# A change to a kernel

A Trainium2 kernel in raw Bass. Each change is traced through the code before it is run; then its result is given, and at the end why.

## The inputs

From the reference program:

~~~python
kernel_name = 'mk_dlrm_tower_d1_rec_r8_35d7d6'
~~~

The reference program's inputs, by name, type and shape:

~~~text
r_dense_t: float32 [512, 256]
ids: int32 [512, 26]
tbl_0: float32 [1000, 64]
tbl_1: float32 [1000, 64]
tbl_2: float32 [1000, 64]
tbl_3: float32 [1000, 64]
tbl_4: float32 [125000, 64]
tbl_5: float32 [1250, 64]
tbl_6: float32 [12500, 64]
tbl_7: float32 [12500, 64]
tbl_8: float32 [1250, 64]
tbl_9: float32 [1250, 64]
tbl_10: float32 [1000, 64]
tbl_11: float32 [125000, 64]
tbl_12: float32 [12500, 64]
tbl_13: float32 [1000, 64]
tbl_14: float32 [1250, 64]
tbl_15: float32 [1250, 64]
tbl_16: float32 [1250, 64]
tbl_17: float32 [125000, 64]
tbl_18: float32 [12500, 64]
tbl_19: float32 [1000, 64]
tbl_20: float32 [1250, 64]
tbl_21: float32 [1250, 64]
tbl_22: float32 [12500, 64]
tbl_23: float32 [1000, 64]
tbl_24: float32 [12500, 64]
tbl_25: float32 [12500, 64]
W_top1: float32 [768, 512]
b_top1: float32 [512]
W_top2: float32 [512, 256]
b_top2: float32 [256]
W_top3: float32 [256, 1]
L0_rec_Wd: float32 [128, 256]
L0_rec_gd: float32 [128]
L0_rec_bd: float32 [128]
L0_rec_Ws: float32 [128, 64]
L0_rec_gs: float32 [128]
L0_rec_bs: float32 [128]
L0_rec_Wsi: float32 [32, 26]
L0_rec_gsi: float32 [32]
L0_rec_bsi: float32 [32]
L0_rec_Wl: float32 [512, 528]
L0_rec_gl: float32 [512]
L0_rec_bl: float32 [512]
~~~

## The kernel

This version passes the check below. Parts that the changes do not touch are left out, as marked.

~~~python
from contextlib import ExitStack
import concourse.bass as bass
import numpy as np
from concourse import mybir
P = 128
BATCH, N_SPARSE, D_SPARSE, D_DENSE = 512, 26, 64, 256
E, PROJ, MAXD, DIMS_IN_USE = 128, 32, 512, 384
H1, H2 = 512, 256
EPS = 1e-5
QUARTERS = 4
QB = BATCH // QUARTERS
UNITS = 8
UB = QB // UNITS
TILES = QB * N_SPARSE // P
PERIOD = TILES // 2
BLOCK = 4
GROUPS = QB // BLOCK
CW = PROJ + 2
BT = BLOCK * PROJ
BW = BT + BLOCK + 1
HALVES = 2
HB = UB // BLOCK // HALVES
KD = D_DENSE // P
KZ = DIMS_IN_USE // P
KTOP = KZ + KD
K1, K2 = H1 // P, H2 // P
XROWS = 2 * PROJ + 2
PAIR_TILES = 6
HALFP = PROJ // 2
def chunk_pairs():
    need = [-(-(UB * N_SPARSE * (u + 1)) // (2 * P)) for u in range(UNITS)]
    return [(a, b) for a, b in zip([0] + need[:-1], need)]
# ... lines 33 to 36 left out
        lo, hi = UB * u, UB * (u + 1)
# ... lines 38 to 45 left out
CHUNKS = chunk_pairs()
MIX, MIX_COLS = segments()
def pair_rows():
    rows = []
    for kt in range(PAIR_TILES):
        for k in range(P):
            if kt < 4:
                rows.append((k % PROJ, 4 * kt + k // PROJ))
            else:
                rows.append((HALFP + k % HALFP, HALFP + 8 * (kt - 4) + k // HALFP))
    return rows
def tower(nc, tables, ids, bases, eye, ws, wmix, gs, bs, dense, wd, gd, bd, wl, wlx, gpq, bpq, fold, foldx, xscale,
          w1, b1, w2, b2, w3, gl, bl, out):
    f32, i32 = mybir.dt.float32, mybir.dt.int32
    ALU, ACT, AX = mybir.AluOpType, mybir.ActivationFunctionType, mybir.AxisListType
    scratch = nc.dram_tensor("pairs_scratch", (CW, PROJ, BLOCK, GROUPS), f32, kind="Internal").ap()
    ctx = ExitStack()
    with ctx:
        def sb(name, shape, dt=f32):
            return ctx.enter_context(nc.sbuf_tensor(name, shape, dt))
        def bank(name):
            return ctx.enter_context(nc.psum_tensor(name, [P, 512], f32))
        def sem(name):
            return ctx.enter_context(nc.semaphore(name))
# ... lines 70 to 72 left out
        eye_sb = sb("eye_sb", [P, P])
        emb = sb("emb", [P, TILES, D_SPARSE])
        embT = sb("embT", [P, 2, 2 * P])
        ws_sb = sb("ws_sb", [P, E])
        ws_mean = sb("ws_mean", [P, 1])
        sq1 = sb("sq1", [P, 2, 4, E])
        ss1 = sb("ss1", [P, 2, 4])
        std1 = sb("std1", [P, 2, 4])
        rstd1 = sb("rstd1", [P, 2, 4])
        yn = sb("yn", [P, TILES, E])
        mix_sb = sb("mix_sb", [P, MIX_COLS // PROJ, PROJ])
        mix_mean = sb("mix_mean", [P, MIX_COLS // PROJ])
        gs_sb = sb("gs_sb", [E, 1])
        bs_rep = sb("bs_rep", [N_SPARSE, E])
        shift = sb("shift", [E, PROJ])
# ... lines 88 to 93 left out
        crossed = sb("crossed", [P, BW, GROUPS])
        pairsT = sb("pairsT", [P, PAIR_TILES, QB])
        extraT = sb("extraT", [P, QB])
        dense_sb = sb("dense_sb", [P, KD, BATCH])
        wd_sb = sb("wd_sb", [P, KD, E])
        gd_sb = sb("gd_sb", [E, 1])
        bd_sb = sb("bd_sb", [E, 1])
        xstat = sb("xstat", [P, QUARTERS, 6])
        xmv = sb("xmv", [P, QUARTERS, 2])
        xstd = sb("xstd", [P, QUARTERS])
        xrstd = sb("xrstd", [P, QUARTERS])
        xn = sb("xn", [P, QUARTERS, E])
        xT = sb("xT", [E, QUARTERS, BLOCK, GROUPS])
        sx = sb("sx", [1, BATCH])
        ones = sb("ones", [P, 1])
        eps = sb("eps", [P, 1])
        wl_sb = sb("wl_sb", [P, PAIR_TILES, MAXD])
# ... lines 111 to 133 left out
        h2 = sb("h2", [P, K2, QB])
        y_all = sb("y_all", [1, QUARTERS, QB])
        pT = bank("pT")
        pY = ctx.enter_context(nc.psum_tensor("pY", [P, 2, 4, E], f32))
        pA = [bank("pA0"), bank("pA1")]
        pZ = [bank("pZ0"), bank("pZ1")]
        pW = bank("pW")
        ids_in = sem("ids_in")
        ws_in = sem("ws_in")
        dense_in = sem("dense_in")
        mix_in = sem("mix_in")
# ... lines 145 to 147 left out
        consts_ready = sem("consts_ready")
        ws_steps = sem("ws_steps")
        mix_steps = sem("mix_steps")
        x_projected = sem("x_projected")
        x_stats = sem("x_stats")
        x_std = sem("x_std")
        x_rstd = sem("x_rstd")
        x_normed = sem("x_normed")
        x_transposed = sem("x_transposed")
        x_ready = sem("x_ready")
        shift_made = sem("shift_made")
        shift_ready = sem("shift_ready")
        sx_made = sem("sx_made")
        sx_ready = sem("sx_ready")
# ... lines 162 to 175 left out
        yn_ready = sem("yn_ready")
# ... lines 177 to 183 left out
        t_ready = sem("t_ready")
        cross_done = sem("cross_done")
        cross_copied = sem("cross_copied")
        pairs_out = sem("pairs_out")
        pairs_in = sem("pairs_in")
        linked = sem("linked")
        link_stats = sem("link_stats")
        link_mean = sem("link_mean")
# ... lines 192 to 203 left out
        def after(eng, semaphore, value):
            if not (isinstance(value, int) and value <= 0):
                eng.wait_ge(semaphore, value)
        def quarters(eng, step, last_lag):
            for s in range(UNITS):
                step(0, s)
            with eng.Fori(1, QUARTERS) as i:
                for s in range(UNITS):
                    step(i, s)
            for s in range(last_lag + 1):
                step(QUARTERS, s)
        def unit(i, s, lag):
            q, u = (i, s - lag) if s >= lag else (i - 1, s - lag + UNITS)
            if isinstance(i, int) and (q < 0 or q >= QUARTERS):
                return None
            return q, u
        def quarter_step(i, s, at):
            return s == at and not (isinstance(i, int) and i == 0)
        LAG_Y, LAG_YN, LAG_A, LAG_Y2, LAG_T, LAG_Z = 1, 2, 2, 3, 4, 5
        SLOT_LINK, SLOT_TOP = 6, 7
        block = ctx.enter_context(nc.Block())
        @block.gpsimd
        def _(pool):
# ... lines 227 to 237 left out
        def _(sp):
            sp.dma_start(ids_sb[:, :], ids).then_inc(ids_in, 16)
            sp.dma_start(bases_sb[:, :], bases).then_inc(ids_in, 16)
            sp.dma_start(ws_sb[:, :], ws).then_inc(ws_in, 16)
            sp.dma_start(eye_sb[:, :], eye).then_inc(ws_in, 16)
            sp.dma_start(dense_sb[:, :, :], dense).then_inc(dense_in, 16)
            sp.dma_start(wd_sb[:, :, :], wd).then_inc(dense_in, 16)
            sp.dma_start(gd_sb[:, :], gd).then_inc(dense_in, 16)
            sp.dma_start(bd_sb[:, :], bd).then_inc(dense_in, 16)
            sp.dma_start(mix_sb[:, :, :], wmix).then_inc(mix_in, 16)
            sp.dma_start(gs_sb[:, :], gs).then_inc(mix_in, 16)
            sp.dma_start(bs_rep[:, :], bs.broadcast_to([N_SPARSE, E])).then_inc(mix_in, 16)
            sp.dma_start(wl_sb[:, :, :], wl).then_inc(wl_in, 16)
            sp.dma_start(wlx_sb[:, :], wlx).then_inc(wl_in, 16)
            sp.dma_start(gpq_sb[:, :, :], gpq).then_inc(wl_in, 16)
# ... lines 253 to 260 left out
            sp.dma_start(w3_sb[:, :], w3).then_inc(top_in, 16)
            sp.dma_start(gl_sb[:, :], gl).then_inc(top_in, 16)
            sp.dma_start(bl_sb[:, :], bl).then_inc(top_in, 16)
            sp.wait_ge(sx_ready, 1)
            sp.wait_ge(consts_ready, 1)
            def store_pairs(q):
                sp.wait_ge(cross_copied, HALVES * UNITS * (q + 1))
                for b4 in range(BLOCK):
                    sp.dma_start(scratch[0:PROJ, :, b4, :].rearrange("c p g -> p c g"),
                                 crossed[PROJ * b4:PROJ * (b4 + 1), PROJ * b4:PROJ * (b4 + 1), :]
                                 ).then_inc(pairs_out, 16)
                    sp.dma_start(scratch[PROJ:CW, :, b4, :].rearrange("c p g -> p c g"),
                                 crossed[PROJ * b4:PROJ * (b4 + 1), BT + b4:BW:BLOCK - b4, :]).then_inc(pairs_out, 16)
            def load_pairs(q):
                sp.wait_ge(pairs_out, 32 * BLOCK * (q + 1))
                rows = scratch.rearrange("c p b g -> c p (b g)")
                sp.dma_start(pairsT[:, 0:4, :],
                             rows[0:HALFP].rearrange("(t c) p b -> (c p) t b", t=4)).then_inc(pairs_in, 16)
                for t in range(2):
                    c0 = HALFP + 8 * t
                    sp.dma_start(pairsT[:, 4 + t, :], rows[c0:c0 + 8, HALFP:PROJ, :]).then_inc(pairs_in, 16)
                sp.dma_start(extraT[0:2 * PROJ, :],
                             rows[PROJ:CW].rearrange("c p b -> (c p) b")).then_inc(pairs_in, 16)
                sp.wait_ge(sx_ready, 1)
                sp.dma_start(extraT[2 * PROJ:2 * PROJ + 1, :], sx[0:1, bass.ts(q, QB)]).then_inc(pairs_in, 16)
            store_pairs(0)
            load_pairs(0)
            with sp.Fori(1, QUARTERS) as q:
                sp.wait_ge(pairs_in, 80 * q)
                store_pairs(q)
                sp.wait_ge(sx_ready, 1)
                sp.wait_ge(linked, q)
                load_pairs(q)
            sp.wait_ge(pW_free, QUARTERS + 1)
            sp.dma_start(out, y_all[:, :, :]).then_inc(y_out, 16)
            sp.wait_ge(y_out, 16)
        @block.tensor
        def _(pe):
            def prepare():
                pe.wait_ge(dense_in, 64)
                for t in range(QUARTERS):
                    for k in range(KD):
                        mm = nc.tensor.matmul(pW[:, E * t:E * (t + 1)], dense_sb[:, k, P * t:P * (t + 1)],
                                              wd_sb[:, k, :], start=k == 0, stop=k == KD - 1)
                mm.then_inc(x_projected, 1)
                pe.wait_ge(x_normed, 1)
                pe.wait_ge(ws_in, 32)
                for t in range(QUARTERS):
                    mm = nc.tensor.transpose(pA[0][:, P * t:P * (t + 1)], xn[:, t, :], eye_sb[:, :])
                mm.then_inc(x_transposed, 1)
            def prepare_mix():
                pe.wait_ge(mix_steps, 3)
                nc.tensor.matmul(pW[:, 0:PROJ], bs_rep[:, :], mix_sb[0:N_SPARSE, 0, :],
                                 start=True, stop=True).then_inc(shift_made, 1)
                pe.wait_ge(shift_ready, 1)
                pe.wait_ge(x_ready, 1)
                nc.tensor.matmul(pW[0:1, :], ones[:, :], xT[:, :, :, :].rearrange("e q b g -> e (q b g)"),
                                 start=True, stop=True).then_inc(sx_made, 1)
            def prepare_link():
                pe.wait_ge(fold_ready, 1)
                pe.wait_ge(sx_ready, 1)
                for k in range(PAIR_TILES):
                    nc.tensor.matmul(pW[0:XROWS, :], fold_sb[:, k, :], wl_sb[:, k, :], start=k == 0, stop=False)
                nc.tensor.matmul(pW[0:XROWS, :], foldx_sb[:, :], wlx_sb[:, :],
                                 start=False, stop=True).then_inc(wx_made, 1)
# ... lines 326 to 342 left out
            def stage_y(q, u):
                n = UNITS * q + u
                lo, hi = CHUNKS[u]
                pe.wait_ge(embT_ready, n + 1)
                after(pe, yn_ready, n)
                for j in range(hi - lo):
                    for t in range(2):
                        rows = slice(D_SPARSE * t, D_SPARSE * (t + 1))
                        mm = nc.tensor.matmul(pY[:, t, j, :], embT[rows, u % 2, P * j:P * (j + 1)], ws_sb[rows, :],
                                              start=True, stop=True)
                mm.then_inc(projected, 1)
            def stage_a(q, u):
                n = UNITS * q + u
                pe.wait_ge(yn_ready, n + 1)
                after(pe, y2_ready, n - 1)
                segs = MIX[u % len(MIX)]
                for t, first, count, col in segs:
                    tile = PERIOD * (u // len(MIX)) + t
                    mm = nc.tensor.matmul(
                        pA[u % 2][:, PROJ * first:PROJ * (first + count)], yn[:, tile, :],
                        mix_sb[:, col // PROJ:col // PROJ + count, :].rearrange("p b c -> p (b c)"),
                        start=t == segs[0][0], stop=t == segs[-1][0], skip_group_check=True)
                mm.then_inc(mixed, 1)
            def stage_z(q, u):
                n = UNITS * q + u
                pe.wait_ge(t_ready, n + 1)
                pe.wait_ge(x_placed, n + 1)
                for h in range(HALVES):
                    after(pe, cross_copied, HALVES * (n - 1) + h + 1)
                    for j in range(HB):
                        block_tx = tx[:, u % 2, HB * h + j]
                        mm = nc.tensor.matmul(pZ[h][:, BW * j:BW * (j + 1)], block_tx[:, 0:BT],
                                              block_tx, start=True, stop=True)
                    mm.then_inc(cross_done, 1)
            def link(q):
                pe.wait_ge(pairs_in, 80 * (q + 1))
                pe.wait_ge(pW_free, q + 1)
                for k in range(PAIR_TILES):
                    nc.tensor.matmul(pW[:, :], pairsT[:, k, :], wl_sb[:, k, :], start=k == 0, stop=False)
                nc.tensor.matmul(pW[:, :], extraT[0:XROWS, :], wx[:, :], start=False, stop=True).then_inc(linked, 1)
            def transpose_z(q):
                pe.wait_ge(z_ready, q + 1)
                for k in range(KZ):
                    mm = nc.tensor.transpose(pW[:, P * k:P * (k + 1)], zn[:, P * k:P * (k + 1)], eye_sb[:, :])
                mm.then_inc(z_transposed, 1)
# ... lines 388 to 408 left out
            def step(i, s):
                if quarter_step(i, s, SLOT_TOP):
                    transpose_z(i - 1)
                if (at := unit(i, s, LAG_Z)):
                    stage_z(*at)
                if quarter_step(i, s, SLOT_TOP):
                    top1(i - 1)
                if (at := unit(i, s, 0)):
                    stage_t(*at)
                if quarter_step(i, s, SLOT_LINK):
                    link(i - 1)
                if isinstance(i, int) and i == 0:
                    if s == 1:
                        pe.wait_ge(ws_steps, 3)
                    if s == 2:
                        prepare_mix()
                    if s == 5:
                        prepare_link()
                    if s == 6:
                        prepare_top()
                if (at := unit(i, s, LAG_Y)):
                    stage_y(*at)
                if quarter_step(i, s, SLOT_TOP):
                    top2(i - 1)
                if (at := unit(i, s, LAG_A)):
                    stage_a(*at)
                if quarter_step(i, s, SLOT_TOP):
                    top3(i - 1)
            prepare()
            quarters(pe, step, UNITS - 1)
        @block.scalar
        def _(act):
            act.wait_ge(consts_ready, 1)
            act.wait_ge(x_stats, 2 * QUARTERS)
            act.activation(xstd[:, :], xmv[:, :, 1], ACT.Sqrt, bias=eps[:, :]).then_inc(x_std, 1)
            def make_sx():
                act.wait_ge(sx_made, 1)
                act.activation(sx[:, :], pW[0:1, :], ACT.Copy).then_inc(sx_ready, 1)
            def copy_embT(q, u):
                n = UNITS * q + u
                w = P * (CHUNKS[u][1] - CHUNKS[u][0])
                act.wait_ge(transposed, n + 1)
                after(act, projected, n - 1)
                act.activation(embT[:, u % 2, 0:w], pT[:, 0:w], ACT.Copy).then_inc(embT_ready, 1)
            def square1(q, u):
                n = UNITS * q + u
                w = 2 * (CHUNKS[u][1] - CHUNKS[u][0])
                act.wait_ge(projected, n + 1)
                after(act, std1_ready, n - 1)
                for t in range(w):
                    a = act.activation(sq1[:, u % 2, t, :], pY[:, t % 2, t // 2, :], ACT.Square, accum_out=ss1[:, u % 2, t:t + 1])
                a.then_inc(summed1, 1)
            def root1(q, u):
                n = UNITS * q + u
                w = 2 * (CHUNKS[u][1] - CHUNKS[u][0])
                act.wait_ge(summed1, n + 1)
                after(act, rstd1_ready, n - 1)
                act.activation(std1[:, u % 2, 0:w], ss1[:, u % 2, 0:w], ACT.Sqrt, bias=eps[:, :],
                               scale=1.0 / E).then_inc(std1_ready, 1)
            def square2(q, u):
                n = UNITS * q + u
                act.wait_ge(y2_ready, n + 1)
                after(act, summed2, n - 1)
                act.activation(sq2[:, u % 2], y2[:, u % 2], ACT.Square).then_inc(squared2, 1)
# ... lines 473 to 478 left out
            def copy_cross(q, u):
                n = UNITS * q + u
                for h in range(HALVES):
                    act.wait_ge(cross_done, HALVES * n + h + 1)
                    if u == 0 and h == 0:
                        after(act, pairs_out, 32 * BLOCK * q)
                    g = (UB // BLOCK) * u + HB * h
                    act.activation(crossed[:, :, g:g + HB].rearrange("p c g -> p g c"),
                                   pZ[h][:, 0:HB * BW].rearrange("p (g c) -> p g c", c=BW),
# ... lines 488 to 501 left out
            def relu2(q):
                act.wait_ge(top2_done, q + 1)
                for c in range(K2):
                    a = act.activation(h2[:, c, :], pW[:, QB * c:QB * (c + 1)], ACT.Relu, bias=b2_sb[:, c:c + 1])
                a.then_inc(h2_ready, 1)
            def step(i, s):
                if quarter_step(i, s, SLOT_TOP):
                    copy_hz(i - 1)
                if (at := unit(i, s, LAG_Y)):
                    copy_embT(*at)
                if (at := unit(i, s, LAG_Z)):
                    copy_cross(*at)
                if quarter_step(i, s, SLOT_TOP):
                    relu1(i - 1)
                if (at := unit(i, s, LAG_Y2)):
                    square2(*at)
                if isinstance(i, int) and i == 0 and s == 2:
                    make_sx()
                if quarter_step(i, s, SLOT_TOP):
                    relu2(i - 1)
                if (at := unit(i, s, LAG_Y)):
                    square1(*at)
                    root1(*at)
                if quarter_step(i, s, SLOT_LINK):
                    root_link(i - 1)
                if (at := unit(i, s, LAG_Y2)):
                    root2(*at)
            quarters(act, step, UNITS - 1)
        @block.vector
        def _(dve):
            V = nc.vector
            def prepare():
                V.memset(ones[:, :], 1.0)
                V.memset(tx[:, :, :, BW - 1:BW], 1.0)
                V.memset(extraT[2 * PROJ:3 * PROJ, :], 1.0)
                V.memset(eps[:, :], EPS).then_inc(consts_ready, 1)
                dve.wait_ge(ids_in, 32)
                V.tensor_tensor(rows_sb[:, :], ids_sb[:, :], bases_sb[:, :], ALU.add).then_inc(rows_ready, 1)
                dve.wait_ge(ws_in, 32)
                V.tensor_reduce(ws_mean[:, :], ws_sb[:, :], AX.X, ALU.add).then_inc(ws_steps, 1)
                dve.wait_ge(ws_steps, 1)
                V.tensor_scalar(ws_mean[:, :], ws_mean[:, :], 1.0 / E, None, ALU.mult).then_inc(ws_steps, 1)
                dve.wait_ge(ws_steps, 2)
                V.tensor_scalar(ws_sb[:, :], ws_sb[:, :], ws_mean[:, :], None, ALU.subtract).then_inc(ws_steps, 1)
                dve.wait_ge(x_projected, 1)
                for t in range(QUARTERS):
                    V.bn_stats(xstat[:, t, :], pW[:, E * t:E * (t + 1)]).then_inc(x_stats, 1)
                dve.wait_ge(x_stats, QUARTERS)
                for t in range(QUARTERS):
                    V.bn_aggr(xmv[:, t, :], xstat[:, t, :]).then_inc(x_stats, 1)
                dve.wait_ge(x_std, 1)
                V.reciprocal(xrstd[:, :], xstd[:, :]).then_inc(x_rstd, 1)
                dve.wait_ge(x_rstd, 1)
                dve.wait_ge(x_stats, 2 * QUARTERS)
                for t in range(QUARTERS):
                    v = V.tensor_scalar(xn[:, t, :], pW[:, E * t:E * (t + 1)], xmv[:, t, 0:1], xrstd[:, t:t + 1],
                                        ALU.subtract, ALU.mult)
                v.then_inc(x_normed, 1)
                dve.wait_ge(mix_in, 48)
                V.tensor_reduce(mix_mean[:, :], mix_sb[:, :, :], AX.X, ALU.add).then_inc(mix_steps, 1)
                dve.wait_ge(mix_steps, 1)
                V.tensor_scalar(mix_mean[:, :], mix_mean[:, :], 1.0 / PROJ, None, ALU.mult).then_inc(mix_steps, 1)
                dve.wait_ge(x_transposed, 1)
                dve.wait_ge(dense_in, 64)
                V.tensor_scalar(xT[:, :, :, :].rearrange("e q b g -> e (q b g)"), pA[0][:, :], gd_sb[:, :], bd_sb[:, :],
                                ALU.mult, ALU.add).then_inc(x_ready, 1)
                dve.wait_ge(mix_steps, 2)
                V.tensor_tensor(mix_sb[:, :, :], mix_sb[:, :, :],
                                mix_mean[:, :, None].broadcast_to([P, MIX_COLS // PROJ, PROJ]),
                                ALU.subtract).then_inc(mix_steps, 1)
            def make_shift():
                dve.wait_ge(shift_made, 1)
                V.tensor_copy(shift[:, :], pW[:, 0:PROJ]).then_inc(shift_ready, 1)
            def fold_link():
                dve.wait_ge(wl_in, 112)
                V.tensor_tensor(gg[:, :], gpq_sb[:, 0, :], gpq_sb[:, 1, :], ALU.mult).then_inc(gg_ready, 1)
                V.scalar_tensor_tensor(fold_sb[:, :, XROWS - 1], bpq_sb[:, 0, :], float(E), bpq_sb[:, 1, :],
                                       ALU.mult, ALU.mult).then_inc(fold_ready, 1)
            def scale_link():
                dve.wait_ge(wx_made, 1)
                V.tensor_scalar(wx[:, :], pW[0:XROWS, :], xscale_sb[:, :], None, ALU.mult).then_inc(wx_ready, 1)
                dve.wait_ge(gg_ready, 1)
                for k in range(PAIR_TILES):
                    V.tensor_scalar(wl_sb[:, k, :], wl_sb[:, k, :], gg[:, k:k + 1], None,
                                    ALU.mult).then_inc(wl_ready, 1)
            def scale_top():
                dve.wait_ge(bias1_made, 1)
                dve.wait_ge(top_in, 112)
                V.tensor_tensor(bias1[:, :], pW[:, 0:K1], b1_sb[:, :], ALU.add).then_inc(pW_free, 1)
                for k in range(KZ):
                    V.tensor_scalar(w1_sb[:, k, :], w1_sb[:, k, :], gl_sb[:, k:k + 1], None,
                                    ALU.mult).then_inc(w1_ready, 1)
# ... lines 594 to 599 left out
            def norm1(q, u):
                n = UNITS * q + u
                lo, hi = 2 * CHUNKS[u][0], 2 * CHUNKS[u][1]
                m = (hi - lo) // 2
                dve.wait_ge(rstd1_ready, n + 1)
                after(dve, mixed, n - UNITS + 2)
                V.tensor_tensor(yn[:, lo:hi, :].rearrange("p (j t) e -> p t j e", t=2), pY[:, :, 0:m, :],
                                rstd1[:, u % 2, 0:2 * m].rearrange("p (j t) -> p t j", t=2)[:, :, :, None]
                                .broadcast_to([P, 2, m, E]), ALU.mult).then_inc(yn_ready, 1)
            def affine2(q, u):
                n = UNITS * q + u
                dve.wait_ge(mixed, n + 1)
# ... lines 612 to 639 left out
                                y2[:, u % 2].rearrange("e (g b) c -> e g b c", b=BLOCK),
                                rstd2[:, u % 2].rearrange("e (g b) -> e g b", b=BLOCK)[:, :, :, None]
                                .broadcast_to([E, UB // BLOCK, BLOCK, PROJ]), ALU.mult).then_inc(t_ready, 1)
            def link_norm(q):
                dve.wait_ge(linked, q + 1)
                V.bn_stats(wstat[:, :], pW[:, :]).then_inc(link_stats, 1)
                dve.wait_ge(consts_ready, 1)
# ... lines 647 to 655 left out
                y_q = y_all[:, q, :] if isinstance(q, int) else y_all[:, bass.ds(q, 1), :].rearrange("o q b -> o (q b)")
                V.tensor_scalar(y_q, pW[0:1, 0:QB], 1.0, None, ALU.mult).then_inc(pW_free, 1)
            def step(i, s):
                if isinstance(i, int) and i == 0:
                    if s == 2:
                        make_shift()
                    if s == 5:
                        fold_link()
                        scale_link()
                    if s == 6:
                        scale_top()
                if (at := unit(i, s, LAG_Y2)):
                    affine2(*at)
                if (at := unit(i, s, LAG_YN)):
# ... lines 670 to 676 left out
                    link_norm(i - 1)
                if (at := unit(i, s, LAG_Y2)):
                    sum2(*at)
                if quarter_step(i, s, SLOT_TOP):
                    copy_y(i - 1)
            prepare()
            quarters(dve, step, UNITS - 1)
def kernel(**inputs):
    import concourse.bacc as bacc
    from concourse.bass_utils import run_bass_kernel_spmd
# ... lines 687 to 689 left out
    starts = np.cumsum([0] + [t.shape[0] for t in tables[:-1]]).astype(np.int32)
    bases = np.tile(starts, BATCH).reshape(QUARTERS * TILES, P).T
    ids = a["ids"].reshape(QUARTERS * TILES, P).T
    ws = np.concatenate([a["L0_rec_Ws"].T] * 2)
    wmix = np.zeros((P, MIX_COLS // PROJ, PROJ), f32)
    for u, segs in enumerate(MIX):
        for t, first, count, col in segs:
# ... lines 697 to 734 left out
    args = [nc.dram_tensor(k, v.shape, mybir.dt.from_np(v.dtype), kind="ExternalInput").ap() for k, v in arrays.items()]
    out = nc.dram_tensor("out_y", (1, QUARTERS, QB), mybir.dt.float32, kind="ExternalOutput").ap()
# ... lines 737 to 741 left out
~~~

## The check

Each version is built for the chip and then run in the instruction-level simulator with its race detector on. The run must end, and the outputs must be finite and agree with the reference within bounds. A version can fail by a data race, a semaphore race, a deadlock, NaN or inf, wrong values, a read of memory that it has not written, or a refusal by the build. The simulator fills memory that was never written with NaN and refuses most reads of bytes that still belong to an earlier tile. The race detector takes semaphore waits and drains, with what follows from them, as order. Queue order serves between TensorE's matmuls and transposes, except in the row-tile case below; on another engine it does not order a compute instruction's write after an earlier compute instruction's read, whatever the distance. It also counts as data races, when nothing orders them, two engines on one PSUM bank and 32-partition quadrant, reads included; two matmuls from different row tiles of one tiling mode into one bank and quadrant; and two Pool instructions in which different Q7 cores both read or both write the same 16 partitions, the cores being counted from each operand's start partition. A wait on an engine's compute instruction covers its earlier compute instructions. Most reads of SBUF or PSUM bytes last written under another tensor's name are refused, padding included.

## Change 1, to the kernel above

~~~diff
--- before.py
+++ after.py
@@ -15,7 +15,6 @@
 PERIOD = TILES // 2
 BLOCK = 4
 GROUPS = QB // BLOCK
-CW = PROJ + 2
 BT = BLOCK * PROJ
 BW = BT + BLOCK + 1
 HALVES = 2
@@ -25,8 +24,9 @@
 KTOP = KZ + KD
 K1, K2 = H1 // P, H2 // P
 XROWS = 2 * PROJ + 2
-PAIR_TILES = 6
-HALFP = PROJ // 2
+QT = P // PROJ
+PAIR_TILES = PROJ // QT
+RELAY = 2
 def chunk_pairs():
     need = [-(-(UB * N_SPARSE * (u + 1)) // (2 * P)) for u in range(UNITS)]
     return [(a, b) for a, b in zip([0] + need[:-1], need)]
@@ -46,19 +46,11 @@
 CHUNKS = chunk_pairs()
 MIX, MIX_COLS = segments()
 def pair_rows():
-    rows = []
-    for kt in range(PAIR_TILES):
-        for k in range(P):
-            if kt < 4:
-                rows.append((k % PROJ, 4 * kt + k // PROJ))
-            else:
-                rows.append((HALFP + k % HALFP, HALFP + 8 * (kt - 4) + k // HALFP))
-    return rows
+    return [(k % PROJ, QT * kt + k // PROJ) for kt in range(PAIR_TILES) for k in range(P)]
 def tower(nc, tables, ids, bases, eye, ws, wmix, gs, bs, dense, wd, gd, bd, wl, wlx, gpq, bpq, fold, foldx, xscale,
           w1, b1, w2, b2, w3, gl, bl, out):
     f32, i32 = mybir.dt.float32, mybir.dt.int32
     ALU, ACT, AX = mybir.AluOpType, mybir.ActivationFunctionType, mybir.AxisListType
-    scratch = nc.dram_tensor("pairs_scratch", (CW, PROJ, BLOCK, GROUPS), f32, kind="Internal").ap()
     ctx = ExitStack()
     with ctx:
         def sb(name, shape, dt=f32):
@@ -73,8 +65,8 @@
         eye_sb = sb("eye_sb", [P, P])
         emb = sb("emb", [P, TILES, D_SPARSE])
         embT = sb("embT", [P, 2, 2 * P])
-        ws_sb = sb("ws_sb", [P, E])
-        ws_mean = sb("ws_mean", [P, 1])
+        ws_sb = sb("ws_sb", [P, 2, E])
+        ws_mean = sb("ws_mean", [P, 2])
         sq1 = sb("sq1", [P, 2, 4, E])
         ss1 = sb("ss1", [P, 2, 4])
         std1 = sb("std1", [P, 2, 4])
@@ -134,7 +126,7 @@
         h2 = sb("h2", [P, K2, QB])
         y_all = sb("y_all", [1, QUARTERS, QB])
         pT = bank("pT")
-        pY = ctx.enter_context(nc.psum_tensor("pY", [P, 2, 4, E], f32))
+        pY = [bank("pY0"), bank("pY1")]
         pA = [bank("pA0"), bank("pA1")]
         pZ = [bank("pZ0"), bank("pZ1")]
         pW = bank("pW")
@@ -148,6 +140,7 @@
         consts_ready = sem("consts_ready")
         ws_steps = sem("ws_steps")
         mix_steps = sem("mix_steps")
+        mix_ready = sem("mix_ready")
         x_projected = sem("x_projected")
         x_stats = sem("x_stats")
         x_std = sem("x_std")
@@ -184,8 +177,7 @@
         t_ready = sem("t_ready")
         cross_done = sem("cross_done")
         cross_copied = sem("cross_copied")
-        pairs_out = sem("pairs_out")
-        pairs_in = sem("pairs_in")
+        relaid = sem("relaid")
         linked = sem("linked")
         link_stats = sem("link_stats")
         link_mean = sem("link_mean")
@@ -220,7 +212,8 @@
         def quarter_step(i, s, at):
             return s == at and not (isinstance(i, int) and i == 0)
         LAG_Y, LAG_YN, LAG_A, LAG_Y2, LAG_T, LAG_Z = 1, 2, 2, 3, 4, 5
-        SLOT_LINK, SLOT_TOP = 6, 7
+        SLOT_RELAY, SLOT_LINK, SLOT_TOP = (1, 4), 6, 7
+        LINK_SPLIT = 5
         block = ctx.enter_context(nc.Block())
         @block.gpsimd
         def _(pool):
@@ -238,15 +231,15 @@
         def _(sp):
             sp.dma_start(ids_sb[:, :], ids).then_inc(ids_in, 16)
             sp.dma_start(bases_sb[:, :], bases).then_inc(ids_in, 16)
-            sp.dma_start(ws_sb[:, :], ws).then_inc(ws_in, 16)
+            sp.dma_start(ws_sb[:, :, :], ws).then_inc(ws_in, 16)
             sp.dma_start(eye_sb[:, :], eye).then_inc(ws_in, 16)
+            sp.dma_start(mix_sb[:, :, :], wmix).then_inc(mix_in, 16)
+            sp.dma_start(gs_sb[:, :], gs).then_inc(mix_in, 16)
+            sp.dma_start(bs_rep[:, :], bs.broadcast_to([N_SPARSE, E])).then_inc(mix_in, 16)
             sp.dma_start(dense_sb[:, :, :], dense).then_inc(dense_in, 16)
             sp.dma_start(wd_sb[:, :, :], wd).then_inc(dense_in, 16)
             sp.dma_start(gd_sb[:, :], gd).then_inc(dense_in, 16)
             sp.dma_start(bd_sb[:, :], bd).then_inc(dense_in, 16)
-            sp.dma_start(mix_sb[:, :, :], wmix).then_inc(mix_in, 16)
-            sp.dma_start(gs_sb[:, :], gs).then_inc(mix_in, 16)
-            sp.dma_start(bs_rep[:, :], bs.broadcast_to([N_SPARSE, E])).then_inc(mix_in, 16)
             sp.dma_start(wl_sb[:, :, :], wl).then_inc(wl_in, 16)
             sp.dma_start(wlx_sb[:, :], wlx).then_inc(wl_in, 16)
             sp.dma_start(gpq_sb[:, :, :], gpq).then_inc(wl_in, 16)
@@ -261,64 +254,34 @@
             sp.dma_start(w3_sb[:, :], w3).then_inc(top_in, 16)
             sp.dma_start(gl_sb[:, :], gl).then_inc(top_in, 16)
             sp.dma_start(bl_sb[:, :], bl).then_inc(top_in, 16)
-            sp.wait_ge(sx_ready, 1)
-            sp.wait_ge(consts_ready, 1)
-            def store_pairs(q):
-                sp.wait_ge(cross_copied, HALVES * UNITS * (q + 1))
-                for b4 in range(BLOCK):
-                    sp.dma_start(scratch[0:PROJ, :, b4, :].rearrange("c p g -> p c g"),
-                                 crossed[PROJ * b4:PROJ * (b4 + 1), PROJ * b4:PROJ * (b4 + 1), :]
-                                 ).then_inc(pairs_out, 16)
-                    sp.dma_start(scratch[PROJ:CW, :, b4, :].rearrange("c p g -> p c g"),
-                                 crossed[PROJ * b4:PROJ * (b4 + 1), BT + b4:BW:BLOCK - b4, :]).then_inc(pairs_out, 16)
-            def load_pairs(q):
-                sp.wait_ge(pairs_out, 32 * BLOCK * (q + 1))
-                rows = scratch.rearrange("c p b g -> c p (b g)")
-                sp.dma_start(pairsT[:, 0:4, :],
-                             rows[0:HALFP].rearrange("(t c) p b -> (c p) t b", t=4)).then_inc(pairs_in, 16)
-                for t in range(2):
-                    c0 = HALFP + 8 * t
-                    sp.dma_start(pairsT[:, 4 + t, :], rows[c0:c0 + 8, HALFP:PROJ, :]).then_inc(pairs_in, 16)
-                sp.dma_start(extraT[0:2 * PROJ, :],
-                             rows[PROJ:CW].rearrange("c p b -> (c p) b")).then_inc(pairs_in, 16)
-                sp.wait_ge(sx_ready, 1)
-                sp.dma_start(extraT[2 * PROJ:2 * PROJ + 1, :], sx[0:1, bass.ts(q, QB)]).then_inc(pairs_in, 16)
-            store_pairs(0)
-            load_pairs(0)
-            with sp.Fori(1, QUARTERS) as q:
-                sp.wait_ge(pairs_in, 80 * q)
-                store_pairs(q)
-                sp.wait_ge(sx_ready, 1)
-                sp.wait_ge(linked, q)
-                load_pairs(q)
             sp.wait_ge(pW_free, QUARTERS + 1)
             sp.dma_start(out, y_all[:, :, :]).then_inc(y_out, 16)
             sp.wait_ge(y_out, 16)
         @block.tensor
         def _(pe):
-            def prepare():
+            def project_x():
                 pe.wait_ge(dense_in, 64)
                 for t in range(QUARTERS):
                     for k in range(KD):
                         mm = nc.tensor.matmul(pW[:, E * t:E * (t + 1)], dense_sb[:, k, P * t:P * (t + 1)],
                                               wd_sb[:, k, :], start=k == 0, stop=k == KD - 1)
                 mm.then_inc(x_projected, 1)
+            def prepare_shift():
+                pe.wait_ge(mix_ready, 1)
+                nc.tensor.matmul(pZ[0][:, 0:PROJ], bs_rep[:, :], mix_sb[0:N_SPARSE, 0, :],
+                                 start=True, stop=True).then_inc(shift_made, 1)
+            def transpose_x():
                 pe.wait_ge(x_normed, 1)
-                pe.wait_ge(ws_in, 32)
                 for t in range(QUARTERS):
-                    mm = nc.tensor.transpose(pA[0][:, P * t:P * (t + 1)], xn[:, t, :], eye_sb[:, :])
+                    mm = nc.tensor.transpose(pZ[1][:, P * t:P * (t + 1)], xn[:, t, :], eye_sb[:, :])
                 mm.then_inc(x_transposed, 1)
-            def prepare_mix():
-                pe.wait_ge(mix_steps, 3)
-                nc.tensor.matmul(pW[:, 0:PROJ], bs_rep[:, :], mix_sb[0:N_SPARSE, 0, :],
-                                 start=True, stop=True).then_inc(shift_made, 1)
+            def sum_x():
                 pe.wait_ge(shift_ready, 1)
                 pe.wait_ge(x_ready, 1)
-                nc.tensor.matmul(pW[0:1, :], ones[:, :], xT[:, :, :, :].rearrange("e q b g -> e (q b g)"),
+                nc.tensor.matmul(pZ[0][0:1, :], ones[:, :], xT[:, :, :, :].rearrange("e q b g -> e (q b g)"),
                                  start=True, stop=True).then_inc(sx_made, 1)
             def prepare_link():
                 pe.wait_ge(fold_ready, 1)
-                pe.wait_ge(sx_ready, 1)
                 for k in range(PAIR_TILES):
                     nc.tensor.matmul(pW[0:XROWS, :], fold_sb[:, k, :], wl_sb[:, k, :], start=k == 0, stop=False)
                 nc.tensor.matmul(pW[0:XROWS, :], foldx_sb[:, :], wlx_sb[:, :],
@@ -344,16 +307,16 @@
                 n = UNITS * q + u
                 lo, hi = CHUNKS[u]
                 pe.wait_ge(embT_ready, n + 1)
-                after(pe, yn_ready, n)
+                after(pe, yn_ready, n - 1)
                 for j in range(hi - lo):
-                    for t in range(2):
-                        rows = slice(D_SPARSE * t, D_SPARSE * (t + 1))
-                        mm = nc.tensor.matmul(pY[:, t, j, :], embT[rows, u % 2, P * j:P * (j + 1)], ws_sb[rows, :],
-                                              start=True, stop=True)
+                    mm = nc.tensor.matmul(pY[u % 2][:, 2 * E * j:2 * E * (j + 1)], embT[:, u % 2, P * j:P * (j + 1)],
+                                          ws_sb[:, :, :].rearrange("p t e -> p (t e)"), start=True, stop=True)
                 mm.then_inc(projected, 1)
             def stage_a(q, u):
                 n = UNITS * q + u
                 pe.wait_ge(yn_ready, n + 1)
+                if isinstance(q, int) and q == 0 and u < len(MIX):
+                    pe.wait_ge(mix_ready, u + 1)
                 after(pe, y2_ready, n - 1)
                 segs = MIX[u % len(MIX)]
                 for t, first, count, col in segs:
@@ -367,6 +330,8 @@
                 n = UNITS * q + u
                 pe.wait_ge(t_ready, n + 1)
                 pe.wait_ge(x_placed, n + 1)
+                if isinstance(q, int) and n == 0:
+                    pe.wait_ge(sx_ready, 1)
                 for h in range(HALVES):
                     after(pe, cross_copied, HALVES * (n - 1) + h + 1)
                     for j in range(HB):
@@ -374,11 +339,14 @@
                         mm = nc.tensor.matmul(pZ[h][:, BW * j:BW * (j + 1)], block_tx[:, 0:BT],
                                               block_tx, start=True, stop=True)
                     mm.then_inc(cross_done, 1)
-            def link(q):
-                pe.wait_ge(pairs_in, 80 * (q + 1))
+            def link_first(q):
+                pe.wait_ge(relaid, RELAY * (q + 1) + 1)
                 pe.wait_ge(pW_free, q + 1)
-                for k in range(PAIR_TILES):
+                for k in range(LINK_SPLIT):
                     nc.tensor.matmul(pW[:, :], pairsT[:, k, :], wl_sb[:, k, :], start=k == 0, stop=False)
+            def link_rest(q):
+                for k in range(LINK_SPLIT, PAIR_TILES):
+                    nc.tensor.matmul(pW[:, :], pairsT[:, k, :], wl_sb[:, k, :], start=False, stop=False)
                 nc.tensor.matmul(pW[:, :], extraT[0:XROWS, :], wx[:, :], start=False, stop=True).then_inc(linked, 1)
             def transpose_z(q):
                 pe.wait_ge(z_ready, q + 1)
@@ -411,39 +379,48 @@
                     transpose_z(i - 1)
                 if (at := unit(i, s, LAG_Z)):
                     stage_z(*at)
-                if quarter_step(i, s, SLOT_TOP):
-                    top1(i - 1)
                 if (at := unit(i, s, 0)):
                     stage_t(*at)
-                if quarter_step(i, s, SLOT_LINK):
-                    link(i - 1)
                 if isinstance(i, int) and i == 0:
                     if s == 1:
                         pe.wait_ge(ws_steps, 3)
+                if quarter_step(i, s, SLOT_TOP):
+                    top1(i - 1)
+                if quarter_step(i, s, SLOT_LINK):
+                    link_rest(i - 1)
+                if (at := unit(i, s, LAG_Y)):
+                    stage_y(*at)
+                if isinstance(i, int) and i == 0:
+                    if s == 0:
+                        project_x()
+                    if s == 1:
+                        prepare_shift()
                     if s == 2:
-                        prepare_mix()
+                        transpose_x()
+                    if s == 3:
+                        sum_x()
+                if (at := unit(i, s, LAG_A)):
+                    stage_a(*at)
+                if isinstance(i, int) and i == 0:
                     if s == 5:
                         prepare_link()
                     if s == 6:
                         prepare_top()
-                if (at := unit(i, s, LAG_Y)):
-                    stage_y(*at)
                 if quarter_step(i, s, SLOT_TOP):
                     top2(i - 1)
-                if (at := unit(i, s, LAG_A)):
-                    stage_a(*at)
-                if quarter_step(i, s, SLOT_TOP):
                     top3(i - 1)
-            prepare()
+                if quarter_step(i, s, SLOT_LINK - 1):
+                    link_first(i - 1)
+            pe.wait_ge(ws_in, 32)
             quarters(pe, step, UNITS - 1)
         @block.scalar
         def _(act):
-            act.wait_ge(consts_ready, 1)
-            act.wait_ge(x_stats, 2 * QUARTERS)
-            act.activation(xstd[:, :], xmv[:, :, 1], ACT.Sqrt, bias=eps[:, :]).then_inc(x_std, 1)
+            def root_x():
+                act.wait_ge(x_stats, 2 * QUARTERS)
+                act.activation(xstd[:, :], xmv[:, :, 1], ACT.Sqrt, bias=eps[:, :]).then_inc(x_std, 1)
             def make_sx():
                 act.wait_ge(sx_made, 1)
-                act.activation(sx[:, :], pW[0:1, :], ACT.Copy).then_inc(sx_ready, 1)
+                act.activation(sx[:, :], pZ[0][0:1, :], ACT.Copy).then_inc(sx_ready, 1)
             def copy_embT(q, u):
                 n = UNITS * q + u
                 w = P * (CHUNKS[u][1] - CHUNKS[u][0])
@@ -456,7 +433,7 @@
                 act.wait_ge(projected, n + 1)
                 after(act, std1_ready, n - 1)
                 for t in range(w):
-                    a = act.activation(sq1[:, u % 2, t, :], pY[:, t % 2, t // 2, :], ACT.Square, accum_out=ss1[:, u % 2, t:t + 1])
+                    a = act.activation(sq1[:, u % 2, t, :], pY[u % 2][:, E * t:E * (t + 1)], ACT.Square, accum_out=ss1[:, u % 2, t:t + 1])
                 a.then_inc(summed1, 1)
             def root1(q, u):
                 n = UNITS * q + u
@@ -480,8 +457,8 @@
                 n = UNITS * q + u
                 for h in range(HALVES):
                     act.wait_ge(cross_done, HALVES * n + h + 1)
-                    if u == 0 and h == 0:
-                        after(act, pairs_out, 32 * BLOCK * q)
+                    if u % (UNITS // RELAY) == 0 and h == 0:
+                        after(act, relaid, RELAY * (q - 1) + u // (UNITS // RELAY) + 2)
                     g = (UB // BLOCK) * u + HB * h
                     act.activation(crossed[:, :, g:g + HB].rearrange("p c g -> p g c"),
                                    pZ[h][:, 0:HB * BW].rearrange("p (g c) -> p g c", c=BW),
@@ -509,23 +486,27 @@
                     copy_hz(i - 1)
                 if (at := unit(i, s, LAG_Y)):
                     copy_embT(*at)
+                if (at := unit(i, s, LAG_Y2)):
+                    square2(*at)
                 if (at := unit(i, s, LAG_Z)):
                     copy_cross(*at)
                 if quarter_step(i, s, SLOT_TOP):
                     relu1(i - 1)
-                if (at := unit(i, s, LAG_Y2)):
-                    square2(*at)
-                if isinstance(i, int) and i == 0 and s == 2:
-                    make_sx()
-                if quarter_step(i, s, SLOT_TOP):
-                    relu2(i - 1)
                 if (at := unit(i, s, LAG_Y)):
                     square1(*at)
                     root1(*at)
+                if isinstance(i, int) and i == 0:
+                    if s == 1:
+                        root_x()
+                    if s == 4:
+                        make_sx()
+                if quarter_step(i, s, SLOT_TOP):
+                    relu2(i - 1)
                 if quarter_step(i, s, SLOT_LINK):
                     root_link(i - 1)
                 if (at := unit(i, s, LAG_Y2)):
                     root2(*at)
+            act.wait_ge(consts_ready, 1)
             quarters(act, step, UNITS - 1)
         @block.vector
         def _(dve):
@@ -533,45 +514,50 @@
             def prepare():
                 V.memset(ones[:, :], 1.0)
                 V.memset(tx[:, :, :, BW - 1:BW], 1.0)
-                V.memset(extraT[2 * PROJ:3 * PROJ, :], 1.0)
+                V.memset(extraT[2 * PROJ:3 * PROJ, :], 1.0).then_inc(relaid, 1)
                 V.memset(eps[:, :], EPS).then_inc(consts_ready, 1)
                 dve.wait_ge(ids_in, 32)
                 V.tensor_tensor(rows_sb[:, :], ids_sb[:, :], bases_sb[:, :], ALU.add).then_inc(rows_ready, 1)
                 dve.wait_ge(ws_in, 32)
-                V.tensor_reduce(ws_mean[:, :], ws_sb[:, :], AX.X, ALU.add).then_inc(ws_steps, 1)
+                V.tensor_reduce(ws_mean[:, :], ws_sb[:, :, :], AX.X, ALU.add).then_inc(ws_steps, 1)
                 dve.wait_ge(ws_steps, 1)
                 V.tensor_scalar(ws_mean[:, :], ws_mean[:, :], 1.0 / E, None, ALU.mult).then_inc(ws_steps, 1)
                 dve.wait_ge(ws_steps, 2)
-                V.tensor_scalar(ws_sb[:, :], ws_sb[:, :], ws_mean[:, :], None, ALU.subtract).then_inc(ws_steps, 1)
+                V.tensor_tensor(ws_sb[:, :, :], ws_sb[:, :, :], ws_mean[:, :, None].broadcast_to([P, 2, E]),
+                                ALU.subtract).then_inc(ws_steps, 1)
+            def centre_mix(u):
+                first = MIX[u][0][3] // PROJ
+                last = (MIX[u + 1][0][3] if u + 1 < len(MIX) else MIX_COLS) // PROJ
+                part, mean = mix_sb[:, first:last, :], mix_mean[:, first:last]
+                dve.wait_ge(mix_in, 48)
+                V.tensor_reduce(mean, part, AX.X, ALU.add).then_inc(mix_steps, 1)
+                dve.wait_ge(mix_steps, 2 * u + 1)
+                V.tensor_scalar(mean, mean, 1.0 / PROJ, None, ALU.mult).then_inc(mix_steps, 1)
+                dve.wait_ge(mix_steps, 2 * u + 2)
+                V.tensor_tensor(part, part, mean[:, :, None].broadcast_to([P, last - first, PROJ]),
+                                ALU.subtract).then_inc(mix_ready, 1)
+            def stats_x():
                 dve.wait_ge(x_projected, 1)
                 for t in range(QUARTERS):
                     V.bn_stats(xstat[:, t, :], pW[:, E * t:E * (t + 1)]).then_inc(x_stats, 1)
                 dve.wait_ge(x_stats, QUARTERS)
                 for t in range(QUARTERS):
                     V.bn_aggr(xmv[:, t, :], xstat[:, t, :]).then_inc(x_stats, 1)
+            def norm_x():
                 dve.wait_ge(x_std, 1)
                 V.reciprocal(xrstd[:, :], xstd[:, :]).then_inc(x_rstd, 1)
                 dve.wait_ge(x_rstd, 1)
-                dve.wait_ge(x_stats, 2 * QUARTERS)
                 for t in range(QUARTERS):
                     v = V.tensor_scalar(xn[:, t, :], pW[:, E * t:E * (t + 1)], xmv[:, t, 0:1], xrstd[:, t:t + 1],
                                         ALU.subtract, ALU.mult)
                 v.then_inc(x_normed, 1)
-                dve.wait_ge(mix_in, 48)
-                V.tensor_reduce(mix_mean[:, :], mix_sb[:, :, :], AX.X, ALU.add).then_inc(mix_steps, 1)
-                dve.wait_ge(mix_steps, 1)
-                V.tensor_scalar(mix_mean[:, :], mix_mean[:, :], 1.0 / PROJ, None, ALU.mult).then_inc(mix_steps, 1)
+            def affine_x():
                 dve.wait_ge(x_transposed, 1)
-                dve.wait_ge(dense_in, 64)
-                V.tensor_scalar(xT[:, :, :, :].rearrange("e q b g -> e (q b g)"), pA[0][:, :], gd_sb[:, :], bd_sb[:, :],
-                                ALU.mult, ALU.add).then_inc(x_ready, 1)
-                dve.wait_ge(mix_steps, 2)
-                V.tensor_tensor(mix_sb[:, :, :], mix_sb[:, :, :],
-                                mix_mean[:, :, None].broadcast_to([P, MIX_COLS // PROJ, PROJ]),
-                                ALU.subtract).then_inc(mix_steps, 1)
+                V.tensor_scalar(xT[:, :, :, :].rearrange("e q b g -> e (q b g)"), pZ[1][:, :], gd_sb[:, :],
+                                bd_sb[:, :], ALU.mult, ALU.add).then_inc(x_ready, 1)
             def make_shift():
                 dve.wait_ge(shift_made, 1)
-                V.tensor_copy(shift[:, :], pW[:, 0:PROJ]).then_inc(shift_ready, 1)
+                V.tensor_copy(shift[:, :], pZ[0][:, 0:PROJ]).then_inc(shift_ready, 1)
             def fold_link():
                 dve.wait_ge(wl_in, 112)
                 V.tensor_tensor(gg[:, :], gpq_sb[:, 0, :], gpq_sb[:, 1, :], ALU.mult).then_inc(gg_ready, 1)
@@ -580,8 +566,9 @@
             def scale_link():
                 dve.wait_ge(wx_made, 1)
                 V.tensor_scalar(wx[:, :], pW[0:XROWS, :], xscale_sb[:, :], None, ALU.mult).then_inc(wx_ready, 1)
+            def scale_wl(tiles):
                 dve.wait_ge(gg_ready, 1)
-                for k in range(PAIR_TILES):
+                for k in tiles:
                     V.tensor_scalar(wl_sb[:, k, :], wl_sb[:, k, :], gg[:, k:k + 1], None,
                                     ALU.mult).then_inc(wl_ready, 1)
             def scale_top():
@@ -600,12 +587,11 @@
             def norm1(q, u):
                 n = UNITS * q + u
                 lo, hi = 2 * CHUNKS[u][0], 2 * CHUNKS[u][1]
-                m = (hi - lo) // 2
+                w = hi - lo
                 dve.wait_ge(rstd1_ready, n + 1)
                 after(dve, mixed, n - UNITS + 2)
-                V.tensor_tensor(yn[:, lo:hi, :].rearrange("p (j t) e -> p t j e", t=2), pY[:, :, 0:m, :],
-                                rstd1[:, u % 2, 0:2 * m].rearrange("p (j t) -> p t j", t=2)[:, :, :, None]
-                                .broadcast_to([P, 2, m, E]), ALU.mult).then_inc(yn_ready, 1)
+                V.tensor_tensor(yn[:, lo:hi, :], pY[u % 2][:, 0:w * E].rearrange("p (t e) -> p t e", e=E),
+                                rstd1[:, u % 2, 0:w, None].broadcast_to([P, w, E]), ALU.mult).then_inc(yn_ready, 1)
             def affine2(q, u):
                 n = UNITS * q + u
                 dve.wait_ge(mixed, n + 1)
@@ -640,6 +626,21 @@
                                 y2[:, u % 2].rearrange("e (g b) c -> e g b c", b=BLOCK),
                                 rstd2[:, u % 2].rearrange("e (g b) -> e g b", b=BLOCK)[:, :, :, None]
                                 .broadcast_to([E, UB // BLOCK, BLOCK, PROJ]), ALU.mult).then_inc(t_ready, 1)
+            def relay(q, part):
+                width = GROUPS // RELAY
+                groups = slice(width * part, width * (part + 1))
+                dve.wait_ge(cross_copied, HALVES * (UNITS * q + UNITS // RELAY * (part + 1)))
+                for b4 in range(BLOCK):
+                    rows, at = slice(PROJ * b4, PROJ * (b4 + 1)), GROUPS * b4 + width * part
+                    for j in range(QT):
+                        V.tensor_copy(pairsT[PROJ * j:PROJ * (j + 1), :, at:at + width],
+                                      crossed[rows, PROJ * b4 + j:PROJ * (b4 + 1):QT, groups])
+                    V.tensor_copy(extraT[0:PROJ, at:at + width], crossed[rows, BT + b4, groups])
+                    last = V.tensor_copy(extraT[PROJ:2 * PROJ, at:at + width], crossed[rows, BW - 1, groups])
+                if part == RELAY - 1:
+                    last = V.tensor_copy(extraT[2 * PROJ:2 * PROJ + 1, :],
+                                         sx[0:1, QB * q:QB * (q + 1)] if isinstance(q, int) else sx[0:1, bass.ts(q, QB)])
+                last.then_inc(relaid, 1)
             def link_norm(q):
                 dve.wait_ge(linked, q + 1)
                 V.bn_stats(wstat[:, :], pW[:, :]).then_inc(link_stats, 1)
@@ -656,14 +657,22 @@
                 y_q = y_all[:, q, :] if isinstance(q, int) else y_all[:, bass.ds(q, 1), :].rearrange("o q b -> o (q b)")
                 V.tensor_scalar(y_q, pW[0:1, 0:QB], 1.0, None, ALU.mult).then_inc(pW_free, 1)
             def step(i, s):
-                if isinstance(i, int) and i == 0:
-                    if s == 2:
-                        make_shift()
-                    if s == 5:
-                        fold_link()
-                        scale_link()
-                    if s == 6:
-                        scale_top()
+                first = isinstance(i, int) and i == 0
+                if first and s == 1:
+                    stats_x()
+                if first and s == 2:
+                    norm_x()
+                    make_shift()
+                if first and s == 3:
+                    affine_x()
+                if first and s == 5:
+                    fold_link()
+                if first and s == 6:
+                    scale_link()
+                    scale_wl(range(0, PAIR_TILES // 2))
+                if first and s == 7:
+                    scale_top()
+                    scale_wl(range(PAIR_TILES // 2, PAIR_TILES))
                 if (at := unit(i, s, LAG_Y2)):
                     affine2(*at)
                 if (at := unit(i, s, LAG_YN)):
@@ -677,9 +686,15 @@
                     link_norm(i - 1)
                 if (at := unit(i, s, LAG_Y2)):
                     sum2(*at)
+                if first and s < len(MIX) - 1:
+                    centre_mix(s + 1)
+                for part in range(RELAY):
+                    if quarter_step(i, s, SLOT_RELAY[part]):
+                        relay(i - 1, part)
                 if quarter_step(i, s, SLOT_TOP):
                     copy_y(i - 1)
             prepare()
+            centre_mix(0)
             quarters(dve, step, UNITS - 1)
 def kernel(**inputs):
     import concourse.bacc as bacc
@@ -690,7 +705,8 @@
     starts = np.cumsum([0] + [t.shape[0] for t in tables[:-1]]).astype(np.int32)
     bases = np.tile(starts, BATCH).reshape(QUARTERS * TILES, P).T
     ids = a["ids"].reshape(QUARTERS * TILES, P).T
-    ws = np.concatenate([a["L0_rec_Ws"].T] * 2)
+    ws = np.zeros((P, 2, E), f32)
+    ws[:D_SPARSE, 0] = ws[D_SPARSE:, 1] = a["L0_rec_Ws"].T
     wmix = np.zeros((P, MIX_COLS // PROJ, PROJ), f32)
     for u, segs in enumerate(MIX):
         for t, first, count, col in segs:
~~~

### Trace

1. Hunks, in order.
 - Constants: `CW` and `HALFP` go; `QT`=4, `PAIR_TILES`=8, `RELAY`=2. `pair_rows` is now full 32x32.
 - DRAM `scratch` goes. `ws_sb` is [P,2,E], `ws_mean` [P,2]. `pY` is two one-bank tensors.
 - Semaphores: `mix_ready`, `relaid` added; `pairs_out`, `pairs_in` removed.
 - SP: mix loads move up; store and load of pairs removed.
 - PE: x preparation is split and moved from pW/pA[0] to pZ. `stage_y` is one K=128 matmul per pair. `stage_a` and `stage_z` gain first-trip waits. `link` is split at tile 5.
 - ACT: `root_x` moves into step 1 and `make_sx` from step 2 to step 4; the `copy_cross` guard uses `relaid`.
 - DVE: per-unit `centre_mix`, staged x work, split `scale_wl`, flat `norm1`, new `relay`.
 - Host: `ws` becomes block diagonal.

2. PSUM: pT, pY0, pY1, pA0, pA1, pZ0, pZ1, pW make 8 banks of 2 KiB, the whole of PSUM. `chunk_pairs` gives needs 2,4,5,7,9,10,12,13, so chunks have 2,2,1,2,2,1,2,1 pairs. The output ends at 2E*2=512 columns, exactly one bank. The SBUF growth is about 4 KiB in `wl_sb`, 1 KiB in `pairsT`, and small tensors. The printed tensors are far below 208 KiB.

3. Values of `stage_y`. Rows 0..63 of `ws` feed slot 0, rows 64..127 slot 1, and the rest is zero. Column 2E*j+E*t is tile 2j+t; `square1` reads E*t and `norm1` reads "p (t e)" into yn[lo+t]. These agree. Zero rows have mean zero and stay zero after the subtraction.

4. Is `after(pe, yn_ready, n - 1)` enough? Unit n reuses the bank of n-2, as 8 is even. yn_ready n-1 means norm1(n-2) is complete. norm1(n-2) waited on rstd1_ready n-1, which stands behind square1. Unit 2 needs yn_ready 1. ACT squares unit n while DVE normalises n-1, in different banks. No collision.

5. `centre_mix`. `mix_steps` goes 1,2 for u=0, 3,4 for u=1, up to 8; the waits are 2u+1 and 2u+2. `mix_ready` u+1 guards `stage_a(0,u)` for the first units, and later ones follow on the same PE queue. `prepare_shift` reads block 0 after mix_ready 1. `segments` is left out, so whether columns are laid out consecutively by unit cannot be confirmed here; the slices rest on that.

6. x path through pW and pZ. `project_x` writes pW at PE step 0. `stats_x` reads it at DVE step 1, `norm_x` at step 2. `prepare_link` writes pW again at step 5, after PE waited on `x_normed` in `transpose_x`; the removed `sx_ready` wait guarded a pW read that now uses pZ[0]. pZ[0]: the shift matmul, then `make_shift`, then `sum_x` behind `shift_ready`, then `make_sx`, then stage_z(0) behind `sx_ready`. pZ[1]: the transposes, then `affine_x`, whose `x_ready` PE waits for in `sum_x`. Every bank handover has a wait.

7. Removed waits on DVE. `norm_x` reads `xmv` without x_stats 8, but `x_std` comes from ACT after that wait. `affine_x` reads `gd_sb` without dense_in; PE waited dense_in 64 ahead of x_transposed. `shift` is read by affine2 (left out): make_shift precedes norm1(0) on DVE, stage_a(0) waits yn_ready 1, and affine2 waits `mixed`. The Trainium skill says a DRAIN does not protect a same-engine read after write; here the chain through PE does. place_x is left out.

8. First trips, for a cycle. DVE step 1 needs x_projected (PE step 0). PE step 1 runs stage_y(0), then `prepare_shift` (mix_ready 1, before the DVE loop). ACT step 1 runs square1(0), root1(0), root_x. DVE step 2 takes x_std and shift_made; PE step 2 takes x_normed. DVE step 3 takes x_transposed; PE step 3 takes x_ready; ACT step 4 takes sx_made; PE step 5 takes sx_ready. PE step 5 `prepare_link` takes fold_ready from the start of DVE step 5, and DVE step 6 takes wx_made. Nothing points forward. prepare_top is left out; a wait there on all of `wl_ready` would close a cycle with `scale_top`, and no printed line shows one.

9. Is scaled `wl_sb` ordered before the link, now that tiles 4..7 come after the first `pW_free`? `link_first(0)` also waits relaid 3, raised by a DVE copy at step (1,4), which covers the earlier DVE writes. The in-place scaling itself follows wx_made, so prepare_link has finished reading.

10. `relaid` counts. The memset gives 1; relay(q,part) leaves 2q+part+2. link_first(q) waits 2q+3: 3, 5, 7, 9, each the value after part 1. The `copy_cross` guard at u=0 is 2q, that is relay(q-1,0); at u=4 it is 2q+1, relay(q-1,1). At q=0 these are 0 (skipped) and 1 (the memset). Only DVE increments it.

11. Reads in `relay`. Part 0 waits 2(8q+4), units 0..3, groups 0..15, reached at ACT step (q+1,0). Part 1 waits 16(q+1), reached at ACT step (q+1,4), whose stage_z needs norm2 from DVE step 3 and which also needs affine2 from earlier in DVE step 4. The relay stands later in that step, so no cycle. ACT may write groups 16 and up while part 0 reads 0..15, disjoint bytes.

12. Contents. For j, columns 32*b4+j step 4 give 8 tiles: tile kt holds c=4kt+j on partitions 32j+p, matching `pair_rows`. Shapes are [32,8,16] both sides. extraT rows 0..31 take BT+b4, 32..63 take BW-1=132, row 64 `sx`, row 65 the memset one; XROWS=66. Columns 32*b4+g equal the old "(b g)". These are one-input copies of at most 32 partitions from quadrant starts, so the skill's two-input quadrant hang has no A instruction. Host use of the rows is in left-out kernel lines.

13. Writes in `relay`. Do they race with link(q-1)? link_norm(q-1) on DVE waits `linked` q at step (q,6), before relay(q,0) at (q+1,1). The memset against the row 64 write: ACT waits relaid 1 before copy_cross(0,4), and part 1 waits that cross_copied. `sx` on DVE has no sx_ready wait, but make_sx is in ACT step 4 and copy_cross(0,0) in step 5; cross_copied covers it.

14. Split link and late steps. Between link_first (end of slot 5) and link_rest (slot 6) only other banks are written by PE. The skill confines a `first_mm` clear to its own bank, so the partial sum survives. pW_free q+1 comes from copy_y(q-1), a quarter earlier. Slot 7: ACT does copy_hz, copy_embT, square2, copy_cross, relu1, square1, root1, relu2, root2; PE offers transpose_z, stage_z, stage_t, top1, stage_y, stage_a, top2, top3. The orders fit. At i=4 all arguments are integers, and pW_free ends at 5 for SP.

15. Forecast. No printed step yields a fault. The riskiest access is relay overwriting pairsT and extraT; `dve.wait_ge(linked, q + 1)` in link_norm closes it. The residual doubt is in left-out prepare_top, segments and kernel. The version is expected to pass.

Verdict before the run: it passes the check (chance of passing: 82 in 100).

### Result

The version passed the check.

## Why change 1 passed

A near version deadlocked:

~~~text
DeadlockException: Deadlock detected!
simulate(): machine quiescent with 6 timeline(s) still parked — deadlock:
  Core 0: DVE waits for PE, PE waits for DVE.
  The program has branches, so an instruction said to be still to come may never run.
  Core 0: DVE is stuck at I-1567 (TensorScalarPtr, kernel.py:568): wx_made (Sem124) is 0 and must be >= 1. PE I-522 (Matmult, kernel.py:287) would add 1, but comes 13 instructions after I-508, where PE is stuck.
[cut]
~~~

From that version to this one:

~~~diff
--- before.py
+++ after.py
@@ -668,9 +668,9 @@
                 if first and s == 5:
                     fold_link()
+                if first and s == 6:
                     scale_link()
-                if first and s == 6:
                     scale_wl(range(0, PAIR_TILES // 2))
+                if first and s == 7:
                     scale_top()
-                if first and s == 7:
                     scale_wl(range(PAIR_TILES // 2, PAIR_TILES))
                 if (at := unit(i, s, LAG_Y2)):
~~~

The deadlock risk lies in the first trip, where PE and DVE wait on each other within one step. On PE at step 5, `stage_a(*at)` comes before `prepare_link()`. With `LAG_A` = 2 it handles unit 3, so `pe.wait_ge(yn_ready, n + 1)` asks for 4. That value comes from `norm1` for unit 3, which DVE issues in its own step 5, after the `first and s == ...` blocks.

The near version put `scale_link()` into DVE step 5, ahead of that `norm1`. Its `dve.wait_ge(wx_made, 1)` needs the last matmul of `prepare_link`, which PE cannot reach. The message shows this: DVE stuck with `wx_made` 0, and the matmul that would raise it behind PE's stuck I-508. That instruction is likely in `stage_a`; the cut message does not name its wait.

Here `if first and s == 6:` stands before `scale_link()`, so `norm1` for unit 3 is issued first. `fold_link()` may stay at step 5, since it waits only on `wl_in`. Likewise `scale_top()` at step 7 follows `norm1` for unit 4, needed by the `stage_a` ahead of `prepare_top()`. The near version had it at step 6; that second cycle is not run. The rule, in-order queues with blocking waits, comes from the code and the message.

On a chip. No chip run of this version is shown, and a pass in the simulator leaves that open.

The trace in hindsight. The forecast was right. Step 8 decided it: it placed `prepare_link` in PE step 5 and `wx_made` in DVE step 6. Its "Nothing points forward" holds, but the step never named the `stage_a` ahead of `prepare_link`, whose need for `norm1` of unit 3 makes step 6 the earliest safe step for a call in the blocks at the head of DVE's `step`. Step 15 named a different access as riskiest, `relay` overwriting `pairsT`; its closing wait in `link_norm` is sound.

Recounted and correct: chunks 2,2,1,2,2,1,2,1; 8 banks; `relaid` waits 3, 5, 7, 9; guards 2q and 2q+1.

Steps 5, 7, 8, 12 and 15 leaned on left-out `segments`, `place_x`, `prepare_top` or `kernel`. The pass settles those doubts for the simulator.

To carry over. When setup work is spread over the steps of a software pipeline, check for each wait what the other engine must get through before the instruction that raises the semaphore. If that includes a wait on something this engine issues later in the same step, the two engines deadlock; one cure is to move the wait behind that instruction, as here to a later step.
